# A change to a kernel

A Trainium2 kernel in Tile for eight cores. Each change is traced through the code before it is run; then its result is given, and at the end why.

## The inputs

From the reference program:

~~~python
kernel_name = 'mk_macaron_d2_jaxref_r8_a8c8f8'
~~~

The reference program's inputs, by name, type and shape, before any split over the cores:

~~~text
L0_attn_x: bfloat16 [1, 2048, 128]
L0_attn_Wq: bfloat16 [128, 128]
L0_attn_Wk: bfloat16 [128, 128]
L0_attn_Wv: bfloat16 [128, 128]
L0_attn_Wo: bfloat16 [128, 128]
L0_ffn_Wr: bfloat16 [8, 128]
L0_ffn_We: bfloat16 [8, 128, 128]
L1_attn_Wq: bfloat16 [128, 128]
L1_attn_bq: bfloat16 [128]
L1_attn_Wk: bfloat16 [128, 128]
L1_attn_bk: bfloat16 [128]
L1_attn_Wv: bfloat16 [128, 128]
L1_attn_bv: bfloat16 [128]
L1_attn_Wo: bfloat16 [128, 128]
L1_attn_bo: bfloat16 [128]
L1_ffn_Wr: bfloat16 [128, 8]
L1_ffn_br: bfloat16 [8]
L1_ffn_W1: bfloat16 [8, 128, 512]
L1_ffn_b1: bfloat16 [8, 512]
L1_ffn_W2: bfloat16 [8, 512, 128]
L1_ffn_b2: bfloat16 [8, 128]
~~~

## The kernel

This version passes the check below.

~~~python
import concourse.bass as bass
from concourse import mybir
F32 = mybir.dt.float32
BF = mybir.dt.bfloat16
U32 = mybir.dt.uint32
ALU = mybir.AluOpType
AF = mybir.ActivationFunctionType
AX = mybir.AxisListType
GROUPS = [list(range(8))]
E_PE, E_ACT, E_DVE = mybir.EngineType.PE, mybir.EngineType.Activation, mybir.EngineType.DVE
SHARD = ("core_a", "core_b", "hbm")
def input_shard_spec():
    return {"L0_attn_x": (None, SHARD, None)}
def kernel(tc, ins, outs):
    nc = tc.nc
    PE, DVE, ACT, POOL, SP = nc.tensor, nc.vector, nc.scalar, nc.gpsimd, nc.sync
    out = outs[0]
    SYNC = mybir.DependencyInfo(mybir.DependencyClass.Sync, mybir.DependencyReason.DATA)
    ACT.preload_act_table_set("natural_log_exp_and_others")
    pid_pe = PE.partition_id()
    with tc.sbuf_pool(name="sb", bufs=1) as sb, tc.psum_pool(name="ps", bufs=1) as pp:
        BANK = 2048
        uid = [0]
        def T(shape, dt=F32, name=None):
            uid[0] += 1
            n = f"{name or 't'}_{uid[0]}"
            return sb.tile(shape, dt, name=n, tag=n)
        def P(shape, bank, dt=F32, name=None):
            uid[0] += 1
            n = f"{name or 'p'}_{uid[0]}"
            return pp.tile(shape, dt, name=n, tag=n, offset=bank * BANK)
        def table(name, after, before=()):
            i = ACT.preload_act_table_set(name)
            tc.add_manual_dep(i.ins, after.ins.name, SYNC, reason="table order")
            return i
        def load(shape, src, name, eng=SP, dt=BF):
            t = T(shape, dt, name)
            i = eng.dma_start(out=t[:], in_=src)
            return t, i
        xin, _ = load([128, 2, 128], ins["L0_attn_x"].rearrange("o (p c) d -> p (o c) d", c=2), "xin")
        wr0, _ = load([8, 128], ins["L0_ffn_Wr"][:, :], "wr0")
        we, _ = load([128, 8, 128], ins["L0_ffn_We"].rearrange("e d f -> d e f"), "we")
        sq = {}
        for n in ["L0_attn_Wk", "L0_attn_Wv", "L0_attn_Wq", "L0_attn_Wo"]:
            sq[n], _ = load([128, 128], ins[n][:, :], n)
        late = []
        def load_late(shape, src, name):
            t, i = load(shape, src, name)
            late.append(i)
            return t
        for n in ["L1_attn_Wk", "L1_attn_Wv", "L1_attn_Wq", "L1_attn_Wo"]:
            sq[n] = load_late([128, 128], ins[n][:, :], n)
        wr1 = load_late([128, 8], ins["L1_ffn_Wr"][:, :], "wr1")
        w1 = load_late([128, 8, 512], ins["L1_ffn_W1"].rearrange("e d h -> d e h"), "w1")
        cols = T([128, 3], BF, "cols")
        for j, n in enumerate(["L1_attn_bq", "L1_attn_bk", "L1_attn_bv"]):
            late.append(SP.dma_start(out=cols[:, j : j + 1], in_=ins[n].rearrange("(p o) -> p o", o=1)))
        bo_row = load_late([1, 128], ins["L1_attn_bo"].rearrange("(o d) -> o d", o=1), "bo_row")
        br_row = load_late([1, 8], ins["L1_ffn_br"].rearrange("(o d) -> o d", o=1), "br_row")
        b1 = load_late([8, 512], ins["L1_ffn_b1"][:, :], "b1")
        b2 = load_late([8, 128], ins["L1_ffn_b2"][:, :], "b2")
        w2 = T([128, 8, 4, 128], BF, "w2")
        w2_dma = SP.dma_start(out=w2[:], in_=ins["L1_ffn_W2"].rearrange("e (p k) f -> p e k f", k=4))
        ident = T([128, 128], BF, "ident")
        DVE.memset(ident[:], 0.0)
        POOL.affine_select(out=ident[:], in_=ident[:], pattern=[[-1, 128]], compare_op=ALU.not_equal, fill=1.0, base=0, channel_multiplier=1)
        iota8 = T([128, 8], F32, "iota8")
        POOL.iota(iota8[:], pattern=[[1, 8]], base=0, channel_multiplier=0, allow_small_or_imprecise_dtypes=True)
        J = T([128, 8, 128], BF, "J")
        DVE.memset(J[:], -1.0)
        for ee in range(8):
            POOL.affine_select(out=J[:, ee], in_=J[:, ee], pattern=[[-1, 128]], compare_op=ALU.not_equal, fill=float(ee), base=0, channel_multiplier=1)
        ones = T([128, 128], BF, "ones")
        DVE.memset(ones[:], 1.0)
        upper = T([128, 128], BF, "upper")
        POOL.memset(upper[:], 0.0)
        POOL.affine_select(out=upper[:], in_=upper[:], pattern=[[-1, 128]], compare_op=ALU.is_ge, fill=1.0, base=0, channel_multiplier=1)
        before = T([8, 8, 128], BF, "before")
        POOL.memset(before[:], 0.0)
        POOL.affine_select(out=before[:], in_=before[:], pattern=[[-1, 8], [0, 128]], compare_op=ALU.is_ge, fill=1.0, base=0, channel_multiplier=1)
        eps5 = T([128, 1], F32, "eps5")
        POOL.memset(eps5[:], 1e-5)
        eps6 = T([128, 1], F32, "eps6")
        POOL.memset(eps6[:], 1e-6)
        hm = T([128, 16], F32, "hm")
        POOL.memset(hm[:], 1.0)
        POOL.affine_select(out=hm[:], in_=hm[:], pattern=[[-8, 16]], compare_op=ALU.is_ge, fill=0.0, base=0, channel_multiplier=1)
        POOL.affine_select(out=hm[:], in_=hm[:], pattern=[[8, 16]], compare_op=ALU.is_ge, fill=0.0, base=7, channel_multiplier=-1)
        v9 = T([128, 2, 16, 9], BF, "v9")
        hmb = T([128, 16], BF, "hmb")
        hm4 = T([128, 4], F32, "hm4")
        hv = hm[:].rearrange("p (g j) -> p g j", j=4)
        hs = T([128, 2, 4], F32, "hs")
        v9all = T([128, 8, 2, 16, 9], BF, "v9all")
        def more_constants(after):
            ops = [POOL.memset(v9[:], 1.0), POOL.tensor_copy(hmb[:], hm[:])]
            ops.append(POOL.tensor_tensor(out=hs[:], in0=hv[:, 0:2], in1=hv[:, 2:4], op=ALU.add))
            ops.append(POOL.tensor_tensor(out=hm4[:], in0=hs[:, 0], in1=hs[:, 1], op=ALU.add))
            for i in range(8):
                ops.append(POOL.memset(v9all[:, i], 1.0))
            for i in ops:
                tc.add_manual_dep(i.ins, after.ins.name, SYNC, reason="after the first exchange")
        x = T([128, 2, 128], F32, "x")
        pw = P([128, 8], 7, BF, "pw")
        PE.transpose(pw[:], wr0[:], ident[0:8, 0:8])
        wr0T = T([128, 8], BF, "wr0T")
        ACT.copy(wr0T[:], pw[:])
        def transposed(names, bank, after=None):
            pw = P([128, 4, 128], bank, BF, "pw")
            for j, n in enumerate(names):
                i = PE.transpose(pw[:, j, :], sq[n][:], ident[:])
                if after is not None:
                    tc.add_manual_dep(i.ins, after.ins.name, SYNC, reason="off the critical path")
            t = T([128, 4, 128], BF, "wT")
            ACT.copy(t[:], pw[:])
            return t
        def b3(ap, n):
            return ap.unsqueeze(2).to_broadcast([ap.shape[0], ap.shape[1], n])
        io28 = iota8[:].unsqueeze(1).to_broadcast([128, 2, 8])
        dz = T([128, 512], BF, "dz")
        DVE.memset(dz[:], 0.0)
        def warm(k, lhsT, bank):
            t = P([128, 512], bank, F32, "warm")
            for _ in range(k):
                PE.matmul(t[:], lhsT, dz[:], start=True, stop=True)
        class Norm:
            def __init__(self, xt, cs=(0, 1), bank=6):
                self.xt, self.cs, self.bank = xt, cs, bank
                self.a, self.b = cs[0], cs[-1] + 1
                st = T([128, 2, 6], F32, "st")
                self.mv = T([128, 2, 2], F32, "mv")
                for c in cs:
                    DVE.bn_stats(st[:, c, :], xt[:, c, :])
                for c in cs:
                    DVE.bn_aggr(self.mv[:, c, :], st[:, c, :])
            def centred(self):
                self.xc = T([128, 2, 128], BF, "xc")
                self.xcT = T([128, 2, 128], BF, "xcT")
                pt = P([128, 2, 128], self.bank, BF, "pt")
                for c in self.cs:
                    DVE.tensor_scalar(self.xc[:, c, :], self.xt[:, c, :], self.mv[:, c, 0:1], None, ALU.subtract)
                    PE.transpose(pt[:, c, :], self.xc[:, c, :], ident[:])
                DVE.tensor_copy(self.xcT[:, self.a : self.b], pt[:, self.a : self.b])
                return self
            def rstd(self):
                ln = T([128, 2], F32, "ln")
                self.rs = T([128, 2], F32, "rs")
                s = slice(self.a, self.b)
                ACT.activation(ln[:, s], self.mv[:, s, 1], AF.Ln, bias=eps5[:])
                self.rs_op = ACT.activation(self.rs[:, s], ln[:, s], AF.Exp, scale=-0.5)
                return self
            def scaled(self):
                self.xn = T([128, 2, 128], BF, "xn")
                for c in self.cs:
                    DVE.tensor_scalar(self.xn[:, c, :], self.xt[:, c, :], self.mv[:, c, 0:1], self.rs[:, c : c + 1], ALU.subtract, ALU.mult)
                return self
            def transposes(self, bank):
                self.pt2 = P([128, 2, 128], bank, BF, "pt")
                for c in self.cs:
                    PE.transpose(self.pt2[:, c, :], self.xn[:, c, :], ident[:])
                return self
            def scaledT(self, bank):
                self.transposes(bank)
                self.xnT = T([128, 2, 128], BF, "xnT")
                DVE.tensor_copy(self.xnT[:, self.a : self.b], self.pt2[:, self.a : self.b])
                return self
        def moe0(xt, w0, extra):
            n = Norm(xt)
            warm(w0, dz[:, 0:128], 5)
            n.rstd()
            n.centred()
            warm(1, n.xc[:, 0, :], 5)
            lg = P([128, 2, 8], 7, F32, "lg")
            for c in range(2):
                PE.matmul(lg[:, c, :], n.xcT[:, c, :], wr0T[:], start=True, stop=True)
            ys = T([128, 2, 8, 128], BF, "ys")
            def experts(c, hf):
                y = P([128, 4, 128], 2 * c + hf, F32, "y")
                PE.matmul(y[:], n.xcT[:, c, :], we[:, 4 * hf : 4 * hf + 4, :], start=True, stop=True)
                ACT.copy(ys[:, c, 4 * hf : 4 * hf + 4, :], y[:])
            experts(0, 0)
            experts(0, 1)
            m8 = T([128, 2, 8], F32, "m8")
            ix = T([128, 2, 8], U32, "ix")
            for c in range(2):
                DVE.max(m8[:, c, :], lg[:, c, :])
            for c in range(2):
                DVE.max_index(ix[:, c, :], m8[:, c, :], lg[:, c, :])
            eq = T([128, 2, 2, 8], BF, "eq")
            for k in range(2):
                DVE.tensor_tensor(out=eq[:, :, k, :], in0=io28, in1=b3(ix[:, :, k], 8), op=ALU.is_equal)
            pc = P([1, 8], 7, F32, "pc")
            for j in range(4):
                PE.matmul(pc[:], ones[:, 0:1], eq[:, j % 2, j // 2, :], start=j == 0, stop=j == 3)
            experts(1, 0)
            ixf = T([128, 2, 2], F32, "ixf")
            DVE.tensor_copy(ixf[:], ix[:, :, 0:2])
            D = T([128, 2, 2, 8, 128], BF, "D")
            DVE.tensor_scalar(D[:, 0, 0], J[:], ixf[:, 0, 0:1], None, ALU.is_equal)
            cnt = T([1, 8], BF, "cnt")
            DVE.tensor_copy(cnt[:], pc[:])
            allc = T([8, 8], BF, "allc")
            with tc.collective(replica_groups=GROUPS, shared_outs=[allc[:]], sems=1) as cc:
                inc = cc.remote_dma_broadcast_einops(allc[:], cnt[:], remote_sem=cc.sems[0], repeat="R p e -> S (R p) e")
                cc.wait_inc(cc.sems[0], inc, acquire=[allc[:]])
            DVE.tensor_scalar(D[:, 0, 1], J[:], ixf[:, 0, 1:2], None, ALU.is_equal)
            d = T([128, 2], F32, "d")
            DVE.tensor_tensor(out=d[:], in0=m8[:, :, 1], in1=m8[:, :, 0], op=ALU.subtract)
            DVE.tensor_tensor(out=d[:], in0=d[:], in1=n.rs[:], op=ALU.mult)
            e = T([128, 2], F32, "e")
            ACT.activation(e[:], d[:], AF.Exp)
            experts(1, 1)
            pos = P([128, 2, 8], 4, F32, "pos")
            for c in range(2):
                for j in range(4):
                    PE.matmul(pos[:, c, :], upper[:], eq[:, j // 2, j % 2, :], start=c + j == 0, stop=False, skip_group_check=True)
                if c == 1:
                    for k in range(2):
                        PE.matmul(pos[:, 1, :], ident[:], eq[:, 0, k, :], start=False, stop=False, skip_group_check=True)
            sel = [P([128, 2, 128], 6 + c, F32, "sel") for c in range(2)]
            def choose(c, k):
                for ee in range(8):
                    PE.matmul(sel[c][:, k, :], D[:, c, k, ee, :], ys[:, c, ee, :], start=ee + k == 0, stop=ee == 7, skip_group_check=True)
            choose(0, 0)
            choose(0, 1)
            for k in range(2):
                DVE.tensor_scalar(D[:, 1, k], J[:], ixf[:, 1, k : k + 1], None, ALU.is_equal)
                choose(1, k)
            extra(n)
            s = T([128, 2], F32, "s")
            DVE.tensor_scalar(s[:], e[:], 2.0, 2.0, ALU.mult, ALU.add)
            DVE.reciprocal(s[:], s[:])
            ga = T([128, 2, 2], F32, "ga")
            DVE.tensor_tensor(out=ga[:, :, 0], in0=s[:], in1=n.rs[:], op=ALU.mult)
            DVE.tensor_tensor(out=ga[:, :, 1], in0=ga[:, :, 0], in1=e[:], op=ALU.mult)
            g = T([128, 4, 8], F32, "g")
            DVE.tensor_tensor(out=g[:], in0=eq[:].rearrange("p c k e -> p (c k) e"), in1=b3(ga[:].rearrange("p c k -> p (c k)"), 8), op=ALU.mult)
            for c in range(2):
                PE.matmul(pos[:, c, :], before[:, bass.ds(pid_pe, 1), :], allc[:], start=False, stop=True, skip_group_check=True)
            gk = T([128, 2, 2, 8], F32, "gk")
            gv = g[:].rearrange("p (c k) e -> p c k e", k=2)
            for k in range(2):
                fin = DVE.scalar_tensor_tensor(out=gk[:, :, k], in0=pos[:], scalar=769.0, in1=gv[:, :, k], op0=ALU.is_lt, op1=ALU.mult)
            gs = T([128, 2, 2], F32, "gs")
            DVE.tensor_reduce(gs[:], gk[:], axis=AX.X, op=ALU.add)
            for k in range(2):
                for c in range(2):
                    DVE.scalar_tensor_tensor(out=x[:, c, :], in0=sel[c][:, k, :], scalar=gs[:, c, k : k + 1], in1=(xt if k == 0 else x)[:, c, :], op0=ALU.mult, op1=ALU.add)
            return fin
        def linattn(xt, w):
            n = Norm(xt)
            warm(3, dz[:, 0:128], 0)
            n.rstd().centred()
            warm(1, n.xc[:, 0, :], 0)
            pka = P([128, 2, 128], 5, F32, "pka")
            pkb = P([128, 2, 128], 4, F32, "pkb")
            pv = P([128, 2, 128], 3, F32, "pv")
            for c in range(2):
                PE.matmul(pka[:, c, :], n.xcT[:, c, :], w[:, 0, :], start=True, stop=True)
            for c in range(2):
                PE.matmul(pkb[:, c, :], n.xcT[:, c, :], w[:, 0, :], start=True, stop=True)
            for c in range(2):
                PE.matmul(pv[:, c, :], n.xcT[:, c, :], w[:, 1, :], start=True, stop=True)
            n.scaled().transposes(6)
            warm(3, n.xc[:, 0, :], 0)
            ek = T([128, 2, 128], F32, "ek")
            rk = T([128, 2, 128], F32, "rk")
            kf = T([128, 2, 128], BF, "kf")
            for c in range(2):
                ACT.activation(ek[:, c], pka[:, c], AF.Exp, scale=n.rs[:, c : c + 1])
                DVE.tensor_scalar(rk[:, c], pkb[:, c], n.rs[:, c : c + 1], 0.0, ALU.mult, ALU.max)
            for c in range(2):
                ACT.mul(v9[:, c, :, 0:8], pv[:, c].rearrange("p (h m) -> p h m", m=8), n.rs[:, c : c + 1])
            DVE.scalar_tensor_tensor(out=kf[:], in0=rk[:], scalar=1.0, in1=ek[:], op0=ALU.add, op1=ALU.min)
            pkk = P([128, 16, 9], 7, F32, "pkk")
            for c in range(2):
                PE.matmul(pkk[:], kf[:, c, :], v9[:, c, :, :], start=c == 0, stop=c == 1)
            n.xnT = T([128, 2, 128], BF, "xnT")
            DVE.tensor_copy(n.xnT[:], n.pt2[:])
            pqa = P([128, 256], 2, F32, "pqa")
            pqb = P([128, 256], 1, F32, "pqb")
            PE.matmul(pqa[:], w[:, 2, :], n.xnT[:], start=True, stop=True)
            PE.matmul(pqb[:], w[:, 2, :], n.xnT[:], start=True, stop=True)
            warm(4, n.xc[:, 0, :], 0)
            tm = T([128, 16, 9], F32, "tm")
            DVE.tensor_tensor(out=tm[:], in0=pkk[:], in1=b3(hm[:], 9), op=ALU.mult)
            kvc = T([128, 9], F32, "kvc")
            DVE.tensor_reduce(kvc[:], tm[:].rearrange("p h m -> p m h"), axis=AX.X, op=ALU.add)
            allk = T([128, 8, 9], F32, "allk")
            with tc.collective(replica_groups=GROUPS, shared_outs=[allk[:]], sems=1) as cc:
                inc = cc.remote_dma_broadcast_einops(allk[:], kvc[:], remote_sem=cc.sems[0], repeat="R p e -> S p R e")
                cc.wait_inc(cc.sems[0], inc, acquire=[allk[:]])
            eq = T([128, 256], F32, "eq")
            rq = T([128, 256], F32, "rq")
            qf = T([128, 256], BF, "qf")
            ACT.activation(eq[:], pqa[:], AF.Exp)
            DVE.tensor_single_scalar(rq[:], pqb[:], 0.0, ALU.max)
            DVE.scalar_tensor_tensor(out=qf[:], in0=rq[:], scalar=1.0, in1=eq[:], op0=ALU.add, op1=ALU.min)
            kvs = T([128, 9], F32, "kvs")
            got = DVE.tensor_reduce(kvs[:], allk[:].rearrange("p r m -> p m r"), axis=AX.X, op=ALU.add)
            ksb = T([128, 16, 8], BF, "ksb")
            DVE.tensor_scalar(ksb[:], b3(hm[:], 8), kvs[:, 8:9], None, ALU.mult)
            kvb = T([128, 16, 8], BF, "kvb")
            DVE.tensor_tensor(out=kvb[:], in0=b3(hm[:], 8), in1=kvs[:, 0:8].unsqueeze(1).to_broadcast([128, 16, 8]), op=ALU.mult)
            pd = P([128, 256], 5, F32, "pd")
            PE.matmul(pd[:], ksb[:], qf[:], start=True, stop=True)
            pn = P([128, 256], 4, F32, "pn")
            PE.matmul(pn[:], kvb[:], qf[:], start=True, stop=True)
            warm(3, ksb[:].rearrange("p h m -> p (h m)"), 0)
            den = T([128, 256], F32, "den")
            ACT.activation(den[:], pd[:], AF.Ln, bias=eps6[:])
            rden = T([128, 256], F32, "rden")
            at = T([128, 2, 128], BF, "at")
            po = [P([128, 128], 2 + c, F32, "po") for c in range(2)]
            for c in range(2):
                cs = slice(128 * c, 128 * c + 128)
                ACT.activation(rden[:, cs], den[:, cs], AF.Exp, scale=-1.0)
                DVE.tensor_tensor(out=at[:, c, :], in0=pn[:, cs], in1=rden[:, cs], op=ALU.mult)
                PE.matmul(po[c][:], at[:, c, :], w[:, 3, :], start=True, stop=True)
            for c in range(2):
                DVE.tensor_tensor(out=xt[:, c, :], in0=po[c][:], in1=xt[:, c, :], op=ALU.add)
            return got
        w1v = w1[:].rearrange("d e (p k) -> d e k p", k=4)
        b1v = b1[:].rearrange("e (p k) -> e k p", k=4)
        class Moe1:
            def __init__(self, xt, c):
                self.xt, self.c = xt, c
                self.D = T([128, 8, 128], BF, "D1")
                self.xm = T([128, 8, 128], BF, "xm")
                self.ys = T([128, 8, 128], BF, "ys1")
            def copy(self, eng, o, i):
                if eng == "A":
                    ACT.copy(o, i)
                else:
                    DVE.tensor_copy(o, i)
            def logits(self, n, bank):
                c = self.c
                self.n = n
                self.pl = P([128, 8], bank, F32, "pl")
                PE.matmul(self.pl[:], n.xcT[:, c, :], wr1[:], start=True, stop=True)
                self.lg = T([128, 8], F32, "lg1")
                DVE.scalar_tensor_tensor(out=self.lg[:], in0=self.pl[:], scalar=n.rs[:, c : c + 1], in1=brb[:], op0=ALU.mult, op1=ALU.add)
            def top1(self):
                self.m8 = T([128, 8], F32, "m8")
                DVE.max(self.m8[:], self.lg[:])
            def top1_index(self):
                self.ix = T([128, 8], U32, "ix")
                DVE.max_index(self.ix[:], self.m8[:], self.lg[:])
            def top1_float(self):
                self.ixf = T([128, 1], F32, "ixf")
                DVE.tensor_copy(self.ixf[:], self.ix[:, 0:1])
            def select(self, j):
                DVE.tensor_scalar(self.D[:, 4 * j : 4 * j + 4], J[:, 4 * j : 4 * j + 4], self.ixf[:], None, ALU.is_equal)
            def onehot(self):
                self.Mb = T([128, 8], BF, "Mb")
                DVE.tensor_scalar(self.Mb[:], iota8[:], self.ixf[:], None, ALU.is_equal)
            def onehotT(self, bank, eng):
                pmt = P([8, 128], bank, F32, "pmt")
                PE.matmul(pmt[:], self.Mb[:], ident[:], start=True, stop=True)
                self.MT = T([8, 128], BF, "MT")
                self.copy(eng, self.MT[:], pmt[:])
            def mask(self, j, bank, eng):
                pm = P([128, 4, 128], bank, F32, "pm")
                PE.matmul(pm[:], self.n.xn[:, self.c, :], self.D[:, 4 * j : 4 * j + 4, :], start=True, stop=True)
                self.copy(eng, self.xm[:, 4 * j : 4 * j + 4, :], pm[:])
            def up(self, bank, experts):
                if experts[0] == 0:
                    self.ph = P([128, 4, 128], bank, F32, "ph")
                for ee in experts:
                    for k in range(4):
                        PE.matmul(self.ph[:, k], w1v[:, ee, k, :], self.xm[:, ee], start=ee + k == 0, stop=False, skip_group_check=True)
            def up_bias(self):
                for k in range(4):
                    PE.matmul(self.ph[:, k], b1v[:, k, :], self.MT[:], start=False, stop=True, skip_group_check=True)
            def act(self):
                self.h = T([128, 4, 128], BF, "h")
                return ACT.activation(self.h[:], self.ph[:], AF.Gelu)
            def down(self, lo, hi, bank, eng):
                y = P([128, hi - lo, 128], bank, F32, "y1")
                for k in range(4):
                    PE.matmul(y[:], self.h[:, k, :], w2[:, lo:hi, k, :], start=k == 0, stop=k == 3)
                return lambda: self.copy(eng, self.ys[:, lo:hi, :], y[:])
            def combine(self, bank, o):
                pc = P([128, 128], bank, F32, "pcomb")
                PE.matmul(pc[:], self.MT[:], b2[:], start=True, stop=False)
                for ee in range(8):
                    PE.matmul(pc[:], self.D[:, ee, :], self.ys[:, ee, :], start=False, stop=ee == 7)
                DVE.scalar_tensor_tensor(out=o, in0=pc[:], scalar=0.5, in1=self.xt[:, self.c, :], op0=ALU.mult, op1=ALU.add)
        kT = None
        cst = {}
        def transposed(names, bank):
            pw = P([128, 4, 128], bank, BF, "pw")
            for j, n in enumerate(names):
                PE.transpose(pw[:, j, :], sq[n][:], ident[:])
            t = T([128, 4, 128], BF, "wT")
            ACT.copy(t[:], pw[:])
            return t
        def extra_a(n):
            cst["wA"] = transposed(["L0_attn_Wk", "L0_attn_Wv", "L0_attn_Wq", "L0_attn_Wo"], 5)
        def extra_b(n):
            cst["wB"] = transposed(["L1_attn_Wk", "L1_attn_Wv", "L1_attn_Wq", "L1_attn_Wo"], 5)
        with tc.manual_schedule(engines={E_PE, E_ACT, E_DVE}):
            fin = moe0(xin, 6, extra_a)
            more_constants(fin)
            for i in late:
                tc.add_manual_dep(i.ins, fin.ins.name, SYNC, reason="after the first exchange")
            got = linattn(x, cst["wA"])
            tc.add_manual_dep(w2_dma.ins, got.ins.name, SYNC, reason="after the second exchange")
            moe0(x, 3, extra_b)
        wB = cst["wB"]
        pb = P([128, 2, 128], 5, F32, "pb")
        PE.matmul(pb[0:1, 0, :], cols[:, 2:3], wB[:, 3, :], start=True, stop=True)
        PE.matmul(pb[:, 1, 0:8], ones[0:1, :], br_row[:], start=True, stop=True)
        brow = T([1, 128], BF, "brow")
        colf = T([128, 2], F32, "colf")
        brb = T([128, 8], F32, "brb")
        bqm = T([128, 4], F32, "bqm")
        def small_constants():
            DVE.tensor_tensor(out=brow[:], in0=pb[0:1, 0, :], in1=bo_row[:], op=ALU.add)
            DVE.tensor_copy(colf[:], cols[:, 0:2])
            DVE.tensor_scalar(bqm[:], hm4[:], colf[:, 0:1], None, ALU.mult)
        kT = T([128, 8, 2, 128], BF, "kT")
        qb = T([128, 2, 128], BF, "qb")
        qm = T([128, 2, 4, 128], BF, "qm")
        xall = [None, None]
        an = [T([128, 16, 8], BF, "an") for _ in range(2)]
        kmx = T([16, 2, 4], F32, "kmx")
        qmx = T([16, 2], F32, "qmx")
        xo = T([128, 2, 128], BF, "xo")
        def keys(c, slots, src):
            pk = P([128, 2, 2, 128], 7, F32, "pk")
            m = len(slots)
            for j, i in enumerate(slots):
                PE.matmul(pk[:, 0, j, :], wB[:, 0, :], src(i), start=True, stop=True)
            for j, i in enumerate(slots):
                PE.matmul(pk[:, 1, j, :], src(i), wB[:, 1, :], start=True, stop=True)
            i = slots[0]
            DVE.tensor_scalar(kT[:, i : i + m, c, :], pk[:, 0, 0:m], colf[:, 1:2], None, ALU.add)
            return lambda: DVE.tensor_copy(v9all[:, i : i + m, c, :, 0:8], pk[:, 1, 0:m].rearrange("p i (h m) -> p i h m", m=8))
        def more_keys(c, slots):
            keys(c, slots, lambda i: xall[c][:, bass.ds((pid_pe + i) % 8, 1), :])()
        def send(n, c):
            xa = T([128, 8, 128], BF, "xall")
            with tc.collective(replica_groups=GROUPS, shared_outs=[xa[:]], sems=1) as cc:
                inc = cc.remote_dma_broadcast_einops(xa[:], n.xnT[:, c, :], remote_sem=cc.sems[0], repeat="R p e -> S p R e")
                cc.wait_inc(cc.sems[0], inc, acquire=[xa[:]])
            xall[c] = xa
        def queries(n, c, bank, bank2):
            pq = P([128, 128], bank, F32, "pq1")
            PE.matmul(pq[:], wB[:, 2, :], n.xnT[:, c, :], start=True, stop=True)
            if bank2 is not None:
                pa = P([128, 128], bank2, F32, "pq2")
                PE.matmul(pa[:], wB[:, 2, :], n.xnT[:, c, :], start=True, stop=True)
                for j in (2, 3):
                    ACT.activation(qm[:, c, j, :], pa[:], AF.Identity, bias=bqm[:, j : j + 1], scale=hm4[:, j : j + 1])
            DVE.tensor_scalar(qb[:, c], pq[:], colf[:, 0:1], None, ALU.add)
            for j in range(2 if bank2 is not None else 4):
                DVE.tensor_scalar(qm[:, c, j, :], qb[:, c], hm4[:, j : j + 1], None, ALU.mult)
        entries = [(hf, c, i, hq) for hf in range(2) for c in range(2) for i in range(8) for hq in range(4)]
        units = [(entries[0:3], 0), (entries[3:4], 3)]
        nbank = 0
        for lo, hi in ((4, 64), (64, 128)):
            for j in range(lo, hi, 3):
                units.append((entries[j : min(j + 3, hi)], nbank))
                nbank = 3 - nbank
        lastA = [u for u, (es_, _) in enumerate(units) if es_[0][0] == 0][-1]
        po = [P([128, 16, 9], 6, F32, "po"), None]
        ess = {}
        started = [False, False]
        def scores(u):
            ent, b0 = units[u]
            m = len(ent)
            pS = P([128, m, 4, 128], b0, F32, "pS")
            for j, (hf, c, i, hq) in enumerate(ent):
                r = slice(32 * hq, 32 * hq + 32)
                PE.matmul(pS[:, j], kT[r, i, c, :], qm[r, hf, :, :], start=True, stop=True)
            es = sb.tile([128, 3, 4, 128], BF, name=f"es_{u}", tag="es", bufs=4)
            ess[u] = es
            return ACT.activation(es[:, 0:m], pS[:], AF.Exp, scale=8.0 ** -0.5)
        def av(u):
            es = ess.pop(u)
            for j, (hf, c, i, hq) in enumerate(units[u][0]):
                for h4 in range(4):
                    hh = 4 * hq + h4
                    PE.matmul(po[hf][:, hh, :], es[:, j, h4, :], v9all[:, i, c, hh, :],
                              start=not started[hf], stop=(i == 7 and c == 1), skip_group_check=True)
                    started[hf] = True
        def squares(src, n):
            t = T([128, n], BF, "sq")
            DVE.tensor_tensor(out=t[:], in0=src, in1=src, op=ALU.mult)
            return t
        def sums(t, n, dst):
            ps = P([16, n], 7, F32, "psq")
            PE.matmul(ps[:], hmb[:], t[:], start=True, stop=True)
            DVE.tensor_reduce(dst, ps[:], axis=AX.X, op=ALU.max)
        def divide(hf, p):
            rd = T([128, 16], F32, "rd")
            DVE.reciprocal(rd[:], p[:, :, 8])
            DVE.tensor_tensor(out=an[hf][:], in0=p[:, :, 0:8], in1=b3(rd[:], 8), op=ALU.mult)
        ef = T([128, 16, 128], BF, "ef")
        eT = T([128, 16, 128], BF, "eT")
        mx = T([128, 1], F32, "mx")
        mx4 = T([128, 4], F32, "mx4")
        qh = T([128, 128], BF, "qh")
        acc = T([128, 16, 9], F32, "acc")
        def true_max(hf):
            ks = kT[:].rearrange("p i c t -> p (i c t)")
            with tc.For_i(0, 16) as j:
                hh = bass.ds(j, 1)
                DVE.tensor_scalar(qh[:], qb[:, hf], hm[:, hh], None, ALU.mult)
                for b in range(4):
                    pS = P([128, 512], 6, F32, "pF")
                    PE.matmul(pS[:], qh[:], ks[:, 512 * b : 512 * b + 512], start=True, stop=True)
                    DVE.tensor_reduce(mx4[:, b : b + 1], pS[:], axis=AX.X, op=ALU.max)
                DVE.tensor_reduce(mx[:], mx4[:], axis=AX.X, op=ALU.max)
                DVE.tensor_single_scalar(mx[:], mx[:], -(8.0 ** -0.5), ALU.mult)
                for b in range(4):
                    pS = P([128, 512], 6, F32, "pF")
                    PE.matmul(pS[:], qh[:], ks[:, 512 * b : 512 * b + 512], start=True, stop=True)
                    ACT.activation(ef[:, 4 * b : 4 * b + 4].rearrange("p c k -> p (c k)"), pS[:], AF.Exp, bias=mx[:], scale=8.0 ** -0.5)
                    pT = P([128, 4, 128], 7, BF, "pT")
                    for ch in range(4):
                        PE.transpose(pT[:, ch, :], ef[:, 4 * b + ch, :], ident[:])
                    DVE.tensor_copy(eT[:, 4 * b : 4 * b + 4], pT[:])
                pf = P([128, 9], 6, F32, "pf")
                for ch in range(16):
                    PE.matmul(pf[:], eT[:, ch, :], v9all[:, ch // 2, ch % 2, hh, :], start=ch == 0, stop=ch == 15)
                DVE.tensor_copy(acc[:, hh, :], pf[:])
            divide(hf, acc)
        flag = []
        def check():
            pr = T([16, 3], F32, "pr")
            DVE.tensor_reduce(pr[:, 0:1], kmx[:].rearrange("p c j -> p (c j)"), axis=AX.X, op=ALU.max)
            DVE.tensor_reduce(pr[:, 1:2], qmx[:], axis=AX.X, op=ALU.max)
            DVE.tensor_tensor(out=pr[:, 2:3], in0=pr[:, 0:1], in1=pr[:, 1:2], op=ALU.mult)
            ok = T([16, 1], BF, "ok")
            DVE.tensor_single_scalar(ok[:], pr[:, 2:3], 8.0 * 75.0 * 75.0, ALU.is_le)
            return ok
        def check2(ok):
            pf = P([1, 1], 7, F32, "pflag")
            PE.matmul(pf[:], ok[:], ones[0:16, 0:1], start=True, stop=True)
            fl = T([1, 1], mybir.dt.int32, "fl")
            DVE.tensor_copy(fl[:], pf[:])
            return fl
        def guard(hf):
            with tc.If(flag[0] < 16):
                true_max(hf)
        def project_out(hf, banks):
            pt = P([128, 128], banks[0], BF, "pt")
            PE.transpose(pt[:], an[hf][:].rearrange("p h m -> p (h m)"), ident[:])
            aT = T([128, 128], BF, "aT")
            DVE.tensor_copy(aT[:], pt[:])
            return aT
        def project_out2(hf, banks, aT):
            px = P([128, 128], banks[1], F32, "px")
            PE.matmul(px[:], ones[0:1, 0:128], brow[:], start=True, stop=False)
            PE.matmul(px[:], aT[:], wB[:, 3, :], start=False, stop=True)
            DVE.tensor_tensor(out=x[:, hf, :], in0=px[:], in1=x[:, hf, :], op=ALU.add)
        with tc.manual_schedule(engines={E_PE, E_ACT, E_DVE}):
            A, B = Moe1(x, 0), Moe1(x, 1)
            DVE.tensor_copy(brb[:], pb[:, 1, 0:8])
            n = Norm(x)
            warm(5, dz[:, 0:128], 4)
            n.rstd().centred()
            warm(1, n.xc[:, 0, :], 4)
            A.logits(n, 6)
            B.logits(n, 7)
            n.scaled()
            warm(4, n.xc[:, 0, :], 4)
            for f in ("top1", "top1_index", "top1_float"):
                getattr(A, f)()
                getattr(B, f)()
            A.select(0)
            A.mask(0, 0, "A")
            A.select(1)
            A.mask(1, 1, "D")
            A.onehot()
            B.select(0)
            A.onehotT(6, "A")
            B.mask(0, 2, "A")
            B.select(1)
            B.onehot()
            B.mask(1, 3, "D")
            B.onehotT(7, "A")
            A.up(5, range(8))
            A.up_bias()
            A.act()
            B.up(4, range(8))
            B.up_bias()
            g = B.act()
            table("natural_log_exp_and_others", g)
            small_constants()
            A.down(0, 4, 0, "D")()
            A.down(4, 8, 1, "A")()
            B.down(0, 4, 3, "A")()
            A.combine(6, x[:, 0, :])
            late_copy = B.down(4, 8, 4, "A")
            nA = Norm(x, (0,)).rstd()
            late_copy()
            nA.scaled().scaledT(6)
            send(nA, 0)
            vA = keys(0, [0], lambda i: nA.xnT[:, 0, :])
            queries(nA, 0, 6, 2)
            B.combine(5, x[:, 1, :])
            vA()
            steps = {}
            def at_step(u, f):
                steps.setdefault(u, []).append(f)
            st = {}
            def b_norm():
                st["n"] = Norm(x, (1,)).rstd().scaled()
            def b_send():
                st["n"].scaledT(7)
                send(st["n"], 1)
            def b_own():
                queries(st["n"], 1, 7, None)
                keys(1, [0], lambda i: st["n"].xnT[:, 1, :])()
            at_step(0, b_norm)
            at_step(1, lambda: more_keys(0, [1, 2]))
            at_step(2, b_send)
            at_step(3, lambda: more_keys(0, [3, 4]))
            at_step(4, lambda: more_keys(0, [5, 6]))
            at_step(6, b_own)
            at_step(8, lambda: more_keys(0, [7]))
            at_step(9, lambda: more_keys(1, [1, 2]))
            at_step(11, lambda: more_keys(1, [3, 4]))
            at_step(13, lambda: more_keys(1, [5, 6]))
            at_step(14, lambda: more_keys(1, [7]))
            jobs = [(kT[:, 2 * j : 2 * j + 2, c, :], 256, kmx[:, c, j : j + 1]) for c in range(2) for j in range(4)]
            jobs += [(qb[:, c], 128, qmx[:, c : c + 1]) for c in range(2)]
            sq_t = {}
            for m, (src, w, dst) in enumerate(jobs):
                lo = 9 + m if m < 4 else 12 + m // 2
                at_step(lo, lambda m=m, src=src, w=w: sq_t.__setitem__(m, squares(src, w)))
                at_step(lo + 1 if m < 4 else 11 + m, lambda m=m, w=w, dst=dst: sums(sq_t[m], w, dst))
            at_step(21, lambda: st.__setitem__("ok", check()))
            at_step(22, lambda: st.__setitem__("fl", check2(st["ok"])))
            A2, B2 = Moe1(x, 0), Moe1(x, 1)
            LAG = 2
            def fin_A():
                divide(0, po[0])
                guard(0)
            u0 = lastA + LAG
            at_step(u0 - 1, lambda: flag.append(nc.values_load(st["fl"][:], min_val=0, max_val=16)))
            at_step(u0, fin_A)
            at_step(u0 + 1, lambda: st.__setitem__("aT", project_out(0, (6, 6))))
            at_step(u0 + 2, lambda: project_out2(0, (6, 6), st["aT"]))
            def a_norm():
                st["a"] = Norm(x, (0,), 6)
                st["a"].rstd()
                st["a"].centred().scaled()
            at_step(u0 + 3, a_norm)
            at_step(u0 + 4, lambda: A2.logits(st["a"], 6))
            def a_route():
                A2.top1()
                A2.top1_index()
                A2.top1_float()
                A2.select(0)
                A2.select(1)
                A2.onehot()
            at_step(u0 + 5, a_route)
            at_step(u0 + 6, lambda: A2.onehotT(6, "D"))
            at_step(u0 + 7, lambda: A2.mask(0, 6, "D"))
            at_step(u0 + 8, lambda: A2.mask(1, 6, "D"))
            for ee in range(8):
                at_step(u0 + 10 + ee, lambda ee=ee: A2.up(6, (ee,)))
            at_step(u0 + 18, lambda: A2.up_bias())
            for u in range(len(units)):
                last_exp = scores(u)
                if u >= LAG:
                    av(u - LAG)
                for f in steps.pop(u, []):
                    f()
                if u == lastA + LAG - 1:
                    po[1] = P([128, 16, 9], 7, F32, "po")
            for f in [f for u in sorted(steps) for f in steps[u]]:
                f()
            b0 = units[-1][1]
            wb = b0 + 1
            fb = [b for b in range(6) if b not in (b0, wb)]
            av(len(units) - 2)
            warm(3, ident[:], wb)
            av(len(units) - 1)
            table("gelu_and_others", last_exp)
            g = A2.act()
            divide(1, po[1])
            warm(1, ident[:], wb)
            guard(1)
            table("natural_log_exp_and_others", g)
            aT = project_out(1, (fb[0], fb[1]))
            A2.down(0, 4, fb[2], "A")()
            project_out2(1, (fb[0], fb[1]), aT)
            yc = A2.down(4, 8, fb[3], "A")
            n = Norm(x, (1,), fb[0])
            n.rstd()
            yc()
            n.centred()
            B2.logits(n, fb[1])
            n.scaled()
            table("gelu_and_others", n.rs_op)
            warm(2, n.xc[:, 1, :], wb)
            B2.top1()
            A2.combine(6, xo[:, 0, :])
            B2.top1_index()
            B2.top1_float()
            B2.select(0)
            B2.select(1)
            B2.onehot()
            B2.mask(0, fb[2], "A")
            B2.mask(1, fb[3], "D")
            B2.onehotT(fb[1], "A")
            B2.up(b0, range(8))
            B2.up_bias()
            B2.act()
            warm(2, n.xc[:, 1, :], wb)
            for j, (bank, eng) in enumerate(zip((fb[0], fb[1], fb[2], fb[3]), "ADAD")):
                B2.down(2 * j, 2 * j + 2, bank, eng)()
            B2.combine(6, xo[:, 1, :])
        xg = T([128, 8, 2, 128], BF, "xg")
        outv = out.rearrange("o (r p c) d -> p (o r) c d", r=8, c=2)
        with tc.collective(replica_groups=GROUPS, shared_outs=[xg[:]], sems=2) as cc:
            for c in range(2):
                inc = cc.remote_dma_broadcast_einops(xg[:, :, c, :], xo[:, c, :], remote_sem=cc.sems[c], repeat="R p d -> S p R d")
                cc.wait_inc(cc.sems[c], inc, acquire=[xg[:, :, c, :]])
        SP.dma_start(out=outv, in_=xg[:])
~~~

## The check

Each version is built for the chip and then run in the instruction-level simulator with its race detector on. The run must end, and the outputs must be finite and agree with the reference within bounds. A version can fail by a data race, a semaphore race, a deadlock, NaN or inf, wrong values, a read of memory that it has not written, or a refusal by the build. The simulator fills memory that was never written with NaN and refuses most reads of bytes that still belong to an earlier tile. Tile gives a tile its slot at its first write; tiles of one tag take their slots in the order in which the code first writes them, while other ready work may be reordered; a deadlock over slots is found when the kernel is built. The race detector takes semaphore waits and drains, with what follows from them, as order. Queue order serves between TensorE's matmuls and transposes, except in the row-tile case below; on another engine it does not order a compute instruction's write after an earlier compute instruction's read, whatever the distance. It also counts as data races, when nothing orders them, two engines on one PSUM bank and 32-partition quadrant, reads included; two matmuls from different row tiles of one tiling mode into one bank and quadrant; and two Pool instructions in which different Q7 cores both read or both write the same 16 partitions, the cores being counted from each operand's start partition. A wait on an engine's compute instruction covers its earlier compute instructions. Most reads of SBUF or PSUM bytes last written under another tensor's name are refused, padding included.

## Change 1, to the kernel above

~~~diff
--- before.py
+++ after.py
@@ -61,6 +61,8 @@
         b2 = load_late([8, 128], ins["L1_ffn_b2"][:, :], "b2")
         w2 = T([128, 8, 4, 128], BF, "w2")
         w2_dma = SP.dma_start(out=w2[:], in_=ins["L1_ffn_W2"].rearrange("e (p k) f -> p e k f", k=4))
+        dz = T([128, 512], BF, "dz")
+        DVE.memset(dz[:], 0.0)
         ident = T([128, 128], BF, "ident")
         DVE.memset(ident[:], 0.0)
         POOL.affine_select(out=ident[:], in_=ident[:], pattern=[[-1, 128]], compare_op=ALU.not_equal, fill=1.0, base=0, channel_multiplier=1)
@@ -80,6 +82,8 @@
         POOL.affine_select(out=before[:], in_=before[:], pattern=[[-1, 8], [0, 128]], compare_op=ALU.is_ge, fill=1.0, base=0, channel_multiplier=1)
         eps5 = T([128, 1], F32, "eps5")
         POOL.memset(eps5[:], 1e-5)
+        mhalf = T([128, 2], F32, "mhalf")
+        POOL.memset(mhalf[:], -0.5)
         eps6 = T([128, 1], F32, "eps6")
         POOL.memset(eps6[:], 1e-6)
         hm = T([128, 16], F32, "hm")
@@ -117,8 +121,6 @@
         def b3(ap, n):
             return ap.unsqueeze(2).to_broadcast([ap.shape[0], ap.shape[1], n])
         io28 = iota8[:].unsqueeze(1).to_broadcast([128, 2, 8])
-        dz = T([128, 512], BF, "dz")
-        DVE.memset(dz[:], 0.0)
         def warm(k, lhsT, bank):
             t = P([128, 512], bank, F32, "warm")
             for _ in range(k):
@@ -149,6 +151,13 @@
                 ACT.activation(ln[:, s], self.mv[:, s, 1], AF.Ln, bias=eps5[:])
                 self.rs_op = ACT.activation(self.rs[:, s], ln[:, s], AF.Exp, scale=-0.5)
                 return self
+            def rstd_pool(self):
+                ve = T([128, 2], F32, "ve")
+                self.rs = T([128, 2], F32, "rs")
+                s = slice(self.a, self.b)
+                DVE.tensor_single_scalar(ve[:, s], self.mv[:, s, 1], 1e-5, ALU.add)
+                POOL.tensor_tensor(out=self.rs[:, s], in0=ve[:, s], in1=mhalf[:, s], op=ALU.pow)
+                return self
             def scaled(self):
                 self.xn = T([128, 2, 128], BF, "xn")
                 for c in self.cs:
@@ -194,7 +203,12 @@
                 PE.matmul(pc[:], ones[:, 0:1], eq[:, j % 2, j // 2, :], start=j == 0, stop=j == 3)
             experts(1, 0)
             ixf = T([128, 2, 2], F32, "ixf")
+            d = T([128, 2], F32, "d")
+            DVE.tensor_tensor(out=d[:], in0=m8[:, :, 1], in1=m8[:, :, 0], op=ALU.subtract)
             DVE.tensor_copy(ixf[:], ix[:, :, 0:2])
+            DVE.tensor_tensor(out=d[:], in0=d[:], in1=n.rs[:], op=ALU.mult)
+            e = T([128, 2], F32, "e")
+            ACT.activation(e[:], d[:], AF.Exp)
             D = T([128, 2, 2, 8, 128], BF, "D")
             DVE.tensor_scalar(D[:, 0, 0], J[:], ixf[:, 0, 0:1], None, ALU.is_equal)
             cnt = T([1, 8], BF, "cnt")
@@ -203,12 +217,17 @@
             with tc.collective(replica_groups=GROUPS, shared_outs=[allc[:]], sems=1) as cc:
                 inc = cc.remote_dma_broadcast_einops(allc[:], cnt[:], remote_sem=cc.sems[0], repeat="R p e -> S (R p) e")
                 cc.wait_inc(cc.sems[0], inc, acquire=[allc[:]])
+            s = T([128, 2], F32, "s")
+            ga = T([128, 2, 2], F32, "ga")
+            g = T([128, 4, 8], F32, "g")
+            DVE.tensor_scalar(s[:], e[:], 2.0, 2.0, ALU.mult, ALU.add)
             DVE.tensor_scalar(D[:, 0, 1], J[:], ixf[:, 0, 1:2], None, ALU.is_equal)
-            d = T([128, 2], F32, "d")
-            DVE.tensor_tensor(out=d[:], in0=m8[:, :, 1], in1=m8[:, :, 0], op=ALU.subtract)
-            DVE.tensor_tensor(out=d[:], in0=d[:], in1=n.rs[:], op=ALU.mult)
-            e = T([128, 2], F32, "e")
-            ACT.activation(e[:], d[:], AF.Exp)
+            DVE.reciprocal(s[:], s[:])
+            DVE.tensor_scalar(D[:, 1, 0], J[:], ixf[:, 1, 0:1], None, ALU.is_equal)
+            DVE.tensor_tensor(out=ga[:, :, 0], in0=s[:], in1=n.rs[:], op=ALU.mult)
+            DVE.tensor_scalar(D[:, 1, 1], J[:], ixf[:, 1, 1:2], None, ALU.is_equal)
+            DVE.tensor_tensor(out=ga[:, :, 1], in0=ga[:, :, 0], in1=e[:], op=ALU.mult)
+            DVE.tensor_tensor(out=g[:], in0=eq[:].rearrange("p c k e -> p (c k) e"), in1=b3(ga[:].rearrange("p c k -> p (c k)"), 8), op=ALU.mult)
             experts(1, 1)
             pos = P([128, 2, 8], 4, F32, "pos")
             for c in range(2):
@@ -223,20 +242,11 @@
                     PE.matmul(sel[c][:, k, :], D[:, c, k, ee, :], ys[:, c, ee, :], start=ee + k == 0, stop=ee == 7, skip_group_check=True)
             choose(0, 0)
             choose(0, 1)
-            for k in range(2):
-                DVE.tensor_scalar(D[:, 1, k], J[:], ixf[:, 1, k : k + 1], None, ALU.is_equal)
-                choose(1, k)
+            choose(1, 0)
+            for c in range(2):
+                PE.matmul(pos[:, c, :], before[:, bass.ds(pid_pe, 1), :], allc[:], start=False, stop=True, skip_group_check=True)
+            choose(1, 1)
             extra(n)
-            s = T([128, 2], F32, "s")
-            DVE.tensor_scalar(s[:], e[:], 2.0, 2.0, ALU.mult, ALU.add)
-            DVE.reciprocal(s[:], s[:])
-            ga = T([128, 2, 2], F32, "ga")
-            DVE.tensor_tensor(out=ga[:, :, 0], in0=s[:], in1=n.rs[:], op=ALU.mult)
-            DVE.tensor_tensor(out=ga[:, :, 1], in0=ga[:, :, 0], in1=e[:], op=ALU.mult)
-            g = T([128, 4, 8], F32, "g")
-            DVE.tensor_tensor(out=g[:], in0=eq[:].rearrange("p c k e -> p (c k) e"), in1=b3(ga[:].rearrange("p c k -> p (c k)"), 8), op=ALU.mult)
-            for c in range(2):
-                PE.matmul(pos[:, c, :], before[:, bass.ds(pid_pe, 1), :], allc[:], start=False, stop=True, skip_group_check=True)
             gk = T([128, 2, 2, 8], F32, "gk")
             gv = g[:].rearrange("p (c k) e -> p c k e", k=2)
             for k in range(2):
@@ -562,45 +572,54 @@
             n = Norm(x)
             warm(5, dz[:, 0:128], 4)
             n.rstd().centred()
+            n.xn = T([128, 2, 128], BF, "xn")
+            def xn(c):
+                DVE.tensor_scalar(n.xn[:, c, :], x[:, c, :], n.mv[:, c, 0:1], n.rs[:, c : c + 1], ALU.subtract, ALU.mult)
             warm(1, n.xc[:, 0, :], 4)
+            xn(0)
             A.logits(n, 6)
             B.logits(n, 7)
-            n.scaled()
-            warm(4, n.xc[:, 0, :], 4)
-            for f in ("top1", "top1_index", "top1_float"):
-                getattr(A, f)()
-                getattr(B, f)()
+            warm(6, n.xc[:, 0, :], 4)
+            A.top1()
+            B.top1()
+            A.top1_index()
+            B.top1_index()
+            A.top1_float()
+            B.top1_float()
             A.select(0)
             A.mask(0, 0, "A")
             A.select(1)
-            A.mask(1, 1, "D")
+            A.mask(1, 1, "A")
             A.onehot()
+            xn(1)
             B.select(0)
-            A.onehotT(6, "A")
-            B.mask(0, 2, "A")
             B.select(1)
             B.onehot()
-            B.mask(1, 3, "D")
-            B.onehotT(7, "A")
-            A.up(5, range(8))
+            warm(2, n.xc[:, 0, :], 4)
+            A.up(5, (0, 1, 2, 3))
+            A.onehotT(6, "A")
+            B.mask(0, 2, "D")
+            B.mask(1, 3, "A")
+            B.onehotT(7, "D")
+            A.up(5, (4, 5, 6, 7))
             A.up_bias()
             A.act()
-            B.up(4, range(8))
-            B.up_bias()
-            g = B.act()
-            table("natural_log_exp_and_others", g)
+            B.up(4, (0, 1, 2, 3))
             small_constants()
             A.down(0, 4, 0, "D")()
             A.down(4, 8, 1, "A")()
-            B.down(0, 4, 3, "A")()
+            B.up(4, (4, 5, 6, 7))
+            B.up_bias()
             A.combine(6, x[:, 0, :])
-            late_copy = B.down(4, 8, 4, "A")
-            nA = Norm(x, (0,)).rstd()
-            late_copy()
+            g = B.act()
+            table("natural_log_exp_and_others", g)
+            B.down(0, 4, 2, "A")()
+            nA = Norm(x, (0,)).rstd_pool()
+            B.down(4, 8, 3, "A")()
             nA.scaled().scaledT(6)
             send(nA, 0)
             vA = keys(0, [0], lambda i: nA.xnT[:, 0, :])
-            queries(nA, 0, 6, 2)
+            queries(nA, 0, 6, 1)
             B.combine(5, x[:, 1, :])
             vA()
             steps = {}
@@ -608,9 +627,9 @@
                 steps.setdefault(u, []).append(f)
             st = {}
             def b_norm():
-                st["n"] = Norm(x, (1,)).rstd().scaled()
+                st["n"] = Norm(x, (1,)).rstd_pool()
             def b_send():
-                st["n"].scaledT(7)
+                st["n"].scaled().scaledT(7)
                 send(st["n"], 1)
             def b_own():
                 queries(st["n"], 1, 7, None)
@@ -686,18 +705,14 @@
             divide(1, po[1])
             warm(1, ident[:], wb)
             guard(1)
-            table("natural_log_exp_and_others", g)
             aT = project_out(1, (fb[0], fb[1]))
             A2.down(0, 4, fb[2], "A")()
             project_out2(1, (fb[0], fb[1]), aT)
-            yc = A2.down(4, 8, fb[3], "A")
-            n = Norm(x, (1,), fb[0])
-            n.rstd()
-            yc()
+            A2.down(4, 8, fb[3], "A")()
+            n = Norm(x, (1,), fb[0]).rstd_pool()
             n.centred()
             B2.logits(n, fb[1])
             n.scaled()
-            table("gelu_and_others", n.rs_op)
             warm(2, n.xc[:, 1, :], wb)
             B2.top1()
             A2.combine(6, xo[:, 0, :])
~~~

### Trace

1. The diff, hunk by hunk.
 - `dz` and its DVE memset move up, before `ident`.
 - New `mhalf` [128,2] F32, filled by POOL.
 - New `rstd_pool`: DVE adds 1e-5 into `ve`, then POOL `pow` writes `rs`.
 - `moe0`: `d`, `e`, `s`, `ga`, `g` and the `D[:, 1, k]` selects move earlier; the `allc` matmuls into `pos` (bank 4) move between `choose(1, 0)` and `choose(1, 1)` (bank 7).
 - First Moe1 pair: `n.scaled()` is split into `xn(0)` and `xn(1)`; `A.up` on bank 5 and `B.up` on bank 4 are halved; copies change engine (A.mask 1 to ACT, B.mask 0 to DVE, B.mask 1 to ACT, B.onehotT to DVE); `small_constants()` now follows the first half of `B.up`; B.down goes to banks 2 and 3; `queries` uses bank 1.
 - `b_norm` and `b_send`: `rstd_pool`, with `scaled` moved into `b_send`.
 - Tail: two `table` calls go; `rstd_pool` replaces `rstd`.

2. `dz` and `mhalf`. `DVE.memset(dz[:], 0.0)` precedes every `warm`. `POOL.memset(mhalf[:], -0.5)` fills both columns, and `mhalf[:, s]` reads one column in its three uses, since each has cs of (0,) or (1,). Written before read, under its own name.

3. `rstd_pool` operands. `ve[:, s]` is written by DVE over the same slice that POOL reads. All three operands of the POOL instruction are SBUF F32 [128,1], so the rule that GpSimd cannot touch PSUM holds. `self.mv` is SBUF. Numerically (var + 1e-5)^-0.5 equals exp(-0.5 ln(var + 1e-5)). The Trainium skill does not say whether GpSimd evaluates `pow` as a tensor_tensor operation; that remains a small open risk of refusal.

4. `moe0`. Does DVE wait on ACT, which waits on DVE? ACT order is the copies of experts(0,0), (0,1), (1,0), then `ACT.activation(e[:], d[:], AF.Exp)`, then the copy of experts(1,1). The Exp needs `d`, made on DVE from `m8` and `n.rs`. The next DVE user is `s`, after `cnt`. PE has issued experts(1,0) before any of these, with nothing behind `e`. No cycle.
 The `pos` matmuls wait for `allc`. Its sender needs `cnt`, a DVE copy of `pc`, which PE wrote before `choose`. `choose(1, 1)` needs `D[:, 1, 1]`, made on DVE without `pos`. The only start on bank 4 stays `start=c + j == 0`, so the reordering does not clear its bits. Closed.

5. First Moe1 pair, up to `A.onehot()`. `xn(0)` fills `n.xn[:, 0, :]` before `A.mask(0, 0, "A")` reads it, and `xn(1)` fills slot 1 before `B.mask`. `n.xn` is one tile whose halves are written separately, and each half is read only after its own write. `A.mask(1, 1, "A")` is an ACT copy of bank 1. Nothing fails here.

6. Bank 5 at `A.up(5, (0, 1, 2, 3))`. `up` executes `self.ph = P([128, 4, 128], bank, F32, "ph")`: 2048 bytes at offset 5*2048, the whole bank. Who held the bank before? `pb = P([128, 2, 128], 5, F32, "pb")`: 1024 bytes at the same offset. Its readers are two:
 - `DVE.tensor_copy(brb[:], pb[:, 1, 0:8])`, first in the block;
 - `DVE.tensor_tensor(out=brow[:], in0=pb[0:1, 0, :], in1=bo_row[:], op=ALU.add)`, inside `small_constants`.
 So `ph` can take its bytes only after the `brow` add. The question is whether that add can still run ahead of `A.up`.

7. Engine orders. The block is `tc.manual_schedule(engines={E_PE, E_ACT, E_DVE})`, so these three engines keep the written order.
 Before the change, DVE ran: A.mask(1) copy, A.onehot, B selects, B.onehot, B.mask(1,3) copy, `small_constants`. PE ran all four masks and both onehotT matmuls, and only then `A.up(5, range(8))`. Every DVE instruction ahead of `small_constants` depended only on PE work ahead of `A.up`. PE waited for the `brow` add and went on.
 After the change, PE runs: A.mask(0), A.mask(1), `warm(2, ...)`, `A.up(5, (0, 1, 2, 3))`, A.onehotT, B.mask(0, 2), B.mask(1, 3), B.onehotT, the rest of A.up, and so on.
 DVE runs: `A.onehot()`, `xn(1)`, both B selects, `B.onehot()`, the copy for `B.mask(0, 2, "D")`, the copy for `B.onehotT(7, "D")`, then `small_constants()`.

8. The chain, followed by hand.
 - PE, first A.up matmul (ee=0, k=0): needs bank 5 from `pb`, hence the DVE `brow` add.
 - DVE, `brow` add: sits behind `self.copy(eng, self.xm[:, 4 * j : 4 * j + 4, :], pm[:])` of B.mask(0).
 - That copy reads `pm` in bank 2, written by the PE matmul of B.mask(0).
 - That matmul sits on PE behind A.up.
 This is a closed cycle: A.up, brow add, B.mask copy, B.mask matmul, A.up. The B.onehotT copy in bank 7 closes a second one in the same way.

9. Can anything break it? `pb` is not copied elsewhere, and `small_constants()` has a single call, after `B.up(4, (0, 1, 2, 3))`. DVE cannot lift the add, as it is in the manual set. `pb` has a unique tag, but its place is fixed by `offset=bank * BANK`, so another slot is not available. Could the write go ahead without the release? Then `brow` would read bytes already taken by `ph`; and the former order, where the call was likewise written after `A.up`, would have failed too. That order passes only because `ph` waits for the release.

10. Other banks after this point. B.down on 2 and 3 follows the B.mask copies; `queries(nA, 0, 6, 1)` takes bank 1 after the ACT copy of A.down(4, 8); the scores in banks 0 to 2 follow. `A.combine(6)` follows A.onehotT's ACT copy. `B.up(4)` follows warm tiles, which have no reader. No further cycle appears.

11. Tail. With `table("natural_log_exp_and_others", g)` gone, does the path outside the guard still use Ln or Exp? `rstd_pool` uses neither, so only Gelu and copies remain after the gelu load. `n.rs_op` loses its only use, in the removed `table` call. `n.centred()` still has its bank fb[0], freed by the `aT` copy.

12. Weighing. The cycle of step 8 follows from fixed orders on two engines and one PSUM bank, and holds on every schedule. It is a wait over a tile's place, which is found when the kernel is built. The `pow` question of step 3 is only possible. Forecast: a deadlock over bank 5 between PE's first `A.up` and DVE's `small_constants`.

Verdict before the run: it deadlocks (chance of passing: 5 in 100).

### Result

The version deadlocked.

~~~text
concourse.bass_interp.DeadlockException: Deadlock detected!
Tile ph_201_729 (needed by I-730, InstMatmult from kernel.py::381) is waiting for a slot of tag 'ph_201' (without tag= or offset=, a tile's tag is its name) of pool 'ps' (bufs=1); live tiles on the bytes of that tag's free slots: pb_149_625.
If tiles on the same bytes must be live at the same time, give one of them other bytes, for example with offset= or a larger ring window.
Core 0, ins I-731, InstMatmult from kernel.py::381 deadlocked waiting for instruction I-730, InstMatmult from kernel.py::381 to start in instruction I-731
Core 0, ins I-732, InstMatmult from kernel.py::381 deadlocked waiting for instruction I-731, InstMatmult from kernel.py::381 to start in instruction I-732
Core 0, ins I-734, InstMatmult from kernel.py::381 deadlocked waiting for instruction I-732, InstMatmult from kernels/tile_own_0
~~~

## Trying a fix

Step 8 found this fault: `ph_201_729` is its bank-5 `ph`, I-730 the first `A.up` matmul, and `pb_149_625` the `pb` still live on those bytes. The last line is cut. The repair puts the `brow` add ahead of both DVE copies that need PE work behind `A.up`.

~~~diff
--- before.py
+++ after.py
@@ -596,4 +596,5 @@
             B.select(1)
             B.onehot()
+            small_constants()
             warm(2, n.xc[:, 0, :], 4)
             A.up(5, (0, 1, 2, 3))
@@ -606,5 +607,4 @@
             A.act()
             B.up(4, (0, 1, 2, 3))
-            small_constants()
             A.down(0, 4, 0, "D")()
             A.down(4, 8, 1, "A")()
~~~

On DVE the `brow` add now follows `B.onehot()`, whose inputs come from logits that PE issued before `A.up`, so `pb` is released without anything behind `A.up`. The operands `bo_row`, `cols` and `hm4` wait only on the first exchange. No tile or byte is added. The later banks show no cycle by hand. What remains is what the deadlock could have hidden: whether Pool accepts `ALU.pow`, and the Exp of `guard(1)` with the two table calls gone. Chance of passing: 86 in 100.

The patched version passed the check.

The run confirms that moving the call removes the deadlock and that Pool's `ALU.pow` is accepted; the patched version was not run on a chip. It does not show whether `guard(1)` took its arm. The patch cures the fault for the check, but gives up the late place of `small_constants()`: `A.up` now waits behind `xn(1)`, the B selects and `B.onehot()`. For this repair, only the `brow` add had to move. The forecast's "wait only on the first exchange" is too narrow: `bo_row` and `cols` wait for `fin`, and `hm4` also for `hs`.

## Why change 1 failed

Inside `tc.manual_schedule`, PE, ACT and DVE keep the written order, and a tile placed by offset takes its bytes only after the last use of the earlier tile on them. That use must therefore not stand behind work that needs an instruction written on the waiting engine after the one that waits. The message names `ph` as the tile that waits and `pb` as the live tile; the rest of the cycle is read from the written order in the code.

In the passing kernel all masks and both onehotT matmuls preceded `A.up(5, range(8))` on PE, so everything ahead of the add could finish.

On a chip. The build stops while the instructions are being ordered, so no program exists and nothing reaches a chip.

The trace in hindsight. Steps 6 to 8 decided it: the overlap in bank 5, then the two fixed engine orders. Step 3 left open whether POOL `pow` would be refused. The patched version keeps `rstd_pool`, so the build and the simulator accept it. The second cycle of step 8, through the `B.onehotT(7, "D")` copy, is not named in the message; it hangs on the same `brow` read of `pb`, which the patched version places ahead of both copies, so it is gone too.

To carry over. When a manually ordered block moves a matmul that opens a PSUM tile at a fixed bank ahead of other matmuls, find the last reader, on each engine, of the bank's previous tile, and check that neither that reader nor anything before it on its own engine needs, directly or through another engine, a matmul now written behind the moved one.
